# A change to a kernel

A Trainium2 kernel in raw Bass. Each change is traced through the code before it is run; then its result is given, and at the end why.

## The inputs

From the reference program:

~~~python
kernel_name = 'mk_gnn_resnorm_d4_gnn_r64_39b743'
~~~

The reference program's inputs, by name, type and shape:

~~~text
x: float32 [50000, 128]
src: int32 [25000]
dst: int32 [25000]
edge_weight: float32 [25000]
edge_weight1: float32 [25000, 1]
L0_gnn_W_edge: float32 [257, 128]
L0_gnn_b_edge: float32 [128]
L0_gnn_W_node: float32 [256, 128]
L0_gnn_b_node: float32 [128]
L1_gnn_q_w0: float32 [128, 128]
L1_gnn_q_b0: float32 [128]
L1_gnn_k_w0: float32 [128, 128]
L1_gnn_k_b0: float32 [128]
L1_gnn_v_w0: float32 [128, 128]
L1_gnn_v_b0: float32 [128]
L1_gnn_s_w0: float32 [128, 128]
L1_gnn_s_b0: float32 [128]
L1_gnn_q_w1: float32 [128, 128]
L1_gnn_q_b1: float32 [128]
L1_gnn_k_w1: float32 [128, 128]
L1_gnn_k_b1: float32 [128]
L1_gnn_v_w1: float32 [128, 128]
L1_gnn_v_b1: float32 [128]
L1_gnn_s_w1: float32 [128, 128]
L1_gnn_s_b1: float32 [128]
L2_gnn_W_l: float32 [128, 128]
L2_gnn_b_l: float32 [128]
L2_gnn_W_r: float32 [128, 128]
L2_gnn_b_r: float32 [128]
L2_gnn_W_e: float32 [1, 128]
L2_gnn_att: float32 [4, 32]
L2_gnn_bias: float32 [128]
L2_gnn_ln_w: float32 [128]
L2_gnn_ln_b: float32 [128]
L3_gnn_W: float32 [128, 128]
~~~

## The kernel

This version passes the check below. Parts that the changes do not touch are left out, as marked.

~~~python
from contextlib import ExitStack
import concourse.bass as bass
from concourse import mybir
from concourse.alu_op_type import AluOpType as ALU
F32 = mybir.dt.float32
BF16 = mybir.dt.bfloat16
I32 = mybir.dt.int32
U8 = mybir.dt.uint8
ACT = mybir.ActivationFunctionType
AX_X = mybir.AxisListType.X
P = 128
NODES, EDGES = 50000, 25000
# ... lines 13 to 27 left out
        self.slot = c % 2
        self.half = i + (c - c % 2) // 2
# ... lines 30 to 48 left out
def wait(eng, sem, value):
    if not (isinstance(value, int) and value <= 0):
        eng.wait_ge(sem, value)
def quarters(ap):
    return [ap[:, P * j:P * (j + 1)] for j in range(TILE // P)]
# ... lines 54 to 70 left out
def setup(nc, io, h):
    with ExitStack() as ctx:
        ctx.enter_context(nc.cleanup_on_exit())
        sem = lambda name: nc.alloc_semaphore(name)
# ... lines 75 to 207 left out
def norm_scale(nc, act, h, g, a, b, var, lnv, rstd, var_ready, lnv_ready, rstd_ready, out_ready):
    act.wait_ge(var_ready, g.n + 1)
    wait(act, rstd_ready, g.n)
    nc.scalar.activation(lnv[:, 4 * a:4 * b], var[:, g.slot, 4 * a:4 * b], ACT.Ln, bias=h.eps[:, :],
                         scale=1.0 / P).then_inc(lnv_ready, 1)
    act.wait_ge(lnv_ready, g.n + 1)
    wait(act, out_ready, g.n - 1)
    nc.scalar.activation(rstd[:, g.slot, 4 * a:4 * b], lnv[:, 4 * a:4 * b], ACT.Exp,
                         scale=-0.5).then_inc(rstd_ready, 1)
def norm_apply(nc, dve, t, g, a, b, cen, rstd, xo, rstd_ready, out_ready, node_stored, edge_stored):
    dve.wait_ge(rstd_ready, g.n + 1)
    free_of_stores(dve, t, g, a, b, node_stored, edge_stored)
    scale = rstd[:, g.slot, 4 * a:4 * b].rearrange("p (b o) -> p b o", o=1).to_broadcast([P, 4 * (b - a), P])
    nc.vector.tensor_tensor(by_row(xo[:, g.slot, a:b, :].rearrange("p b n -> p (b n)")),
                            by_row(cen[:, g.slot, a:b, :].rearrange("p b n -> p (b n)")),
                            scale, ALU.mult).then_inc(out_ready, 1)
def free_of_stores(eng, t, g, a, b, node_stored, edge_stored):
    if a == 0:
        wait(eng, node_stored[g.slot], 16 * g.half)
    if b == 3:
        e = Tile(g.i, g.c - 1)
        wait(eng, edge_stored[e.slot], 16 * e.half)
def store_group(sp, g, a, b, t, table, xo, out_ready, node_stored, edge_stored):
    if not g:
        return
    sp.wait_ge(out_ready, g.n + 1)
    if a == 0:
        sp.dma_start(node_rows(table, g.n), xo[:, g.slot, 0:2, :]).then_inc(node_stored[g.slot], 16)
    if b == 3:
        e = Tile(g.i, g.c - 1)
        sp.dma_start(edge_rows(table, e.n), by_row(xo[:, g.slot, 2, :])).then_inc(edge_stored[e.slot], 16)
def all_stored(sp, node_stored, edge_stored):
    for s in range(2):
        sp.wait_ge(node_stored[s], 16 * STEPS // 2)
        sp.wait_ge(edge_stored[s], 16 * STEPS // 2)
def layer0(nc, io, h):
    with ExitStack() as ctx:
        ctx.enter_context(nc.cleanup_on_exit())
        sem = lambda name: nc.alloc_semaphore("e_" + name)
        sb = lambda name, shape, dt=F32: ctx.enter_context(nc.sbuf_tensor(name, shape, dt))
        bank = lambda name: ctx.enter_context(nc.psum_tensor(name, [P, TILE], F32))
# ... lines 249 to 253 left out
        xn, xnT = sb("xn", [P, 2, 2, TILE]), sb("xnT", [P, 2, 2, TILE])
# ... lines 255 to 258 left out
        var, lnv, rstd = sb("var", [P, 2, 12]), sb("lnv", [P, 12]), sb("rstd", [P, 2, 12])
# ... lines 260 to 263 left out
        psE = [bank(f"psE{k}") for k in range(2)]
        src_landed, dst_landed, node_landed, erow_landed, found_landed, node_stored, edge_stored = [
            [sem(f"{n}{s}") for s in range(2)] for n in
            ("src_landed", "dst_landed", "node_landed", "erow_landed", "found_landed", "node_stored", "edge_stored")]
        (starts, ix_ready, found_kept, turned, turned_sb, erow_zero, z_ready, z01_ready, msg_ready, red_ready,
         yn_ready, ye_ready, yn01_ready, ye01_ready, lrn_ready, lre_ready, tn_ready, te_ready,
         en_ready, ee_ready, cn_ready, ce_ready, sq_ready, var_ready, lnv_ready, rstd_ready, out_ready) = map(sem, (
# ... lines 271 to 276 left out
        def _(pool):
            def step(t):
                now, last = t.tile(0), t.tile(1)
                if now:
                    s = now.slot
                    wait(pool, found_landed[s], 128 * now.half)
                    wait(pool, src_landed[s], 64 * now.half)
                    wait(pool, dst_landed[s], 64 * now.half)
# ... lines 285 to 298 left out
                if last:
                    pool.wait_ge(found_landed[last.slot], 128 * (last.half + 1))
# ... lines 301 to 305 left out
        def _(sp):
            sp.wait_ge(erow_zero, 1)
            def step(t):
                now, (g, a, b) = t.tile(0), t.group(2)
                if now:
                    s = now.slot
                    wait(sp, turned, 4 * now.n - 4)
                    sp.dma_start(xn[:, s, :, :], node_rows(x0, now.n)).then_inc(node_landed[s], 16)
# ... lines 314 to 319 left out
        def _(pe):
            def turn(k, now, rows, landed, count):
                pe.wait_ge(landed, count)
                wait(pe, turned_sb, 4 * now.n + k - 1)
                for o, x in zip(quarters(psT[k % 2]), quarters(rows)):
                    ins = nc.tensor.transpose(o, x, h.w["ident"][:, :])
                ins.then_inc(turned, 1)
            def centred(dst, src):
                for o, x in zip(quarters(dst), quarters(src)):
                    ins = nc.tensor.matmul(o, x, h.w["center"][:, :], start=True, stop=True)
                return ins
            def step(t):
                now, last = t.tile(0), t.tile(1)
                if now:
# ... lines 334 to 337 left out
                    turn(3, now, xn[:, s, 1, :], node_landed[s], 16 * (now.half + 1))
# ... lines 339 to 344 left out
                if now:
                    pe.wait_ge(turned_sb, 4 * now.n + 2)
                    pe.wait_ge(erow_landed[s], 16 * (now.half + 1))
# ... lines 348 to 352 left out
                    for b in range(2):
                        pe.wait_ge(turned_sb, 4 * now.n + 3 + b)
# ... lines 355 to 358 left out
                        nc.tensor.matmul(psY[b][:, :], h.w["w_node"][:, :], xnT[:, s, b, :],
                                         start=True, stop=True).then_inc(yn_ready, 1)
                if last:
                    pe.wait_ge(te_ready, last.n + 1)
                    wait(pe, cn_ready, 2 * last.n + 1)
                    centred(psE[0], tT[:, 2, :]).then_inc(ee_ready, 1)
                if now:
                    for b in range(2):
# ... lines 367 to 371 left out
                        centred(psE[b], tT[:, b, :]).then_inc(en_ready, 1)
            run_steps(pe, 1, step)
        @block.scalar
        def _(act):
            nc.scalar.preload_act_table_set(LN_EXP)
            def step(t):
                now, last, (g, a, b) = t.tile(0), t.tile(1), t.group(1)
                if now:
                    s = now.slot
                    for k, dst in enumerate((xsT[:, s, :], xdT[:, s, :], xnT[:, s, 0, :], xnT[:, s, 1, :])):
# ... lines 382 to 388 left out
                        nc.scalar.activation(dst, psT[k % 2][:, :], ACT.Copy).then_inc(turned_sb, 1)
                if last:
                    act.wait_ge(ye_ready, last.n + 1)
                    wait(act, lre_ready, last.n)
                    nc.scalar.activation(y01[:, 2, :], psY[0][:, :], ACT.Identity, bias=h.x01b_node[:, :],
                                         scale=0.01).then_inc(ye01_ready, 1)
                if g:
                    norm_scale(nc, act, h, g, a, b, var, lnv, rstd, var_ready, lnv_ready, rstd_ready, out_ready)
                if now:
                    act.wait_ge(z_ready, now.n + 1)
                    wait(act, msg_ready, now.n)
                    nc.scalar.activation(z01[:, :], psZ[:, :], ACT.Identity, bias=h.x01b_edge[:, :],
                                         scale=0.01).then_inc(z01_ready, 1)
                    for k in range(2):
                        act.wait_ge(yn_ready, 2 * now.n + 1 + k)
                        wait(act, lrn_ready, 2 * now.n - 1 + k)
                        nc.scalar.activation(y01[:, k, :], psY[k][:, :], ACT.Identity, bias=h.x01b_node[:, :],
                                             scale=0.01).then_inc(yn01_ready, 1)
                g, a, b = t.group(0)
                if g:
                    wait(act, out_ready, g.n - 1)
                if last:
                    act.wait_ge(ee_ready, last.n + 1)
                    nc.scalar.activation(cen[:, g.slot, 2, :], psE[0][:, :], ACT.Copy).then_inc(ce_ready, 1)
                if now:
                    for k in range(2):
                        act.wait_ge(en_ready, 2 * now.n + 1 + k)
                        nc.scalar.activation(cen[:, g.slot, k, :], psE[k][:, :], ACT.Copy).then_inc(cn_ready, 1)
                if g:
# ... lines 418 to 421 left out
                    wait(act, var_ready, g.n)
# ... lines 423 to 425 left out
        def _(dve):
            nc.vector.memset(erow[:, :, :], 0.0).then_inc(erow_zero, 1)
            def step(t):
                now, last, (g, a, b) = t.tile(0), t.tile(1), t.group(1)
                if g:
                    norm_sum(nc, dve, g, a, b, sq, var, sq_ready, var_ready, rstd_ready)
# ... lines 432 to 442 left out
                if last:
                    dve.wait_ge(lre_ready, last.n + 1)
                    wait(dve, ee_ready, last.n)
                    nc.vector.tensor_tensor(tT[:, 2, :], lr[:, 2, :], xdT[:, last.slot, :],
                                            ALU.add).then_inc(te_ready, 1)
                if now:
# ... lines 449 to 452 left out
                    nc.vector.tensor_tensor_scan(red[:, s, :], h.cont[:, bass.ds(now.n * TILE, TILE)], msg[:, :],
                                                 first, ALU.mult, ALU.add).then_inc(red_ready, 1)
# ... lines 455 to 459 left out
                    for k in range(2):
                        dve.wait_ge(lrn_ready, 2 * now.n + 1 + k)
                        wait(dve, en_ready, 2 * now.n - 1 + k)
                        nc.vector.tensor_tensor(tT[:, k, :], lr[:, k, :], xnT[:, s, k, :], ALU.add).then_inc(tn_ready, 1)
                if g:
                    norm_apply(nc, dve, t, g, a, b, cen, rstd, xo, rstd_ready, out_ready, node_stored, edge_stored)
            run_steps(dve, 2, step)
def gather_pair(nc, pool, h, now, table, ix, ix_ready, starts, xs, xd, src_landed, dst_landed, turned, per_step):
    s = now.slot
    wait(pool, src_landed[s], 64 * now.half)
    wait(pool, dst_landed[s], 64 * now.half)
# ... lines 471 to 474 left out
    for k, (rows, landed) in enumerate(((xs, src_landed), (xd, dst_landed))):
        for j in range(4):
            at = bass.IndirectOffsetOnAxis(ap=ix[:, s, 4 * k + j:4 * k + j + 1], axis=0)
            pool.indirect_dma_start(out=quarters(rows[:, s, :])[j], out_offset=None, in_=table,
                                    in_offset=at).then_inc(landed[s], 16)
def conv(nc, io, h, layer):
    with ExitStack() as ctx:
        ctx.enter_context(nc.cleanup_on_exit())
        tag = f"c{layer}_"
        sem = lambda name: nc.alloc_semaphore(tag + name)
        sb = lambda name, shape, dt=F32: ctx.enter_context(nc.sbuf_tensor(tag + name, shape, dt))
        bank = lambda name: ctx.enter_context(nc.psum_tensor(tag + name, [P, TILE], F32))
        table, result = (io["x1"], io["h1"]) if layer == 0 else (io["h1"], io["x2"])
        w_q, w_k, w_v = (h.w[f"{k}{layer}"] for k in "qkv")
        w_s = h.w["s0"] if layer == 0 else h.s1c
        to_rows = h.w["ident"] if layer == 0 else h.w["center"]
        s_bias = h.s_b0 if layer == 0 else h.s_b1c
        b_q, b_k, b_v = h.col(f"q_b{layer}"), h.col(f"k_b{layer}"), h.b_vs[:, layer:layer + 1]
# ... lines 493 to 495 left out
        xn, xnT = sb("xn", [P, 2, 2, TILE]), sb("xnT", [P, 2, 2, TILE])
        q, kq = sb("q", [P, TILE]), sb("kq", [P, TILE])
        m = sb("m", [P, 2, TILE + 1])
        drop, dropm, c, u, p = (sb(n, [P, TILE]) for n in ("drop", "dropm", "c", "u", "p"))
        pv, den, num = sb("pv", [P, TILE]), sb("den", [P, 2, TILE]), sb("num", [P, 2, TILE])
        lnd, rden, agg = (sb(n, [P, TILE]) for n in ("lnd", "rden", "agg"))
        pre, xo = sb("pre", [P, 2, 3, TILE]), sb("xo", [P, 2, 3, TILE])
        xe = None if layer else sb("xe", [P, 2, TILE])
        x1r = sb("x1r", [P, 2, 3, TILE]) if layer else None
        sq = sb("sq", [P, 3, TILE]) if layer else None
        var, lnv, rstd = sb("var", [P, 2, 12]), sb("lnv", [P, 12]), sb("rstd", [P, 2, 12])
        psT = [bank(f"psT{k}") for k in range(2)]
        psQ, psV, psA = bank("psQ"), bank("psV"), bank("psA")
        psE = [bank(f"psE{k}") for k in range(3)]
        src_landed, dst_landed, node_landed, x1n_landed, x1e_landed, node_stored, edge_stored = [
            [sem(f"{n}{s}") for s in range(2)] for n in
            ("src_landed", "dst_landed", "node_landed", "x1n_landed", "x1e_landed", "node_stored", "edge_stored")]
        (starts, starts_sp, ix_ready, turned, turned_sb, q_ready, q_sb, k_ready, v_ready, kq_ready, a_ready, carry_ready, m_ready,
         drop_ready, dropm_ready, c_ready, u_ready, p_ready, pv_ready, den_ready, num_ready, lnd_ready, rden_ready,
         agg_ready, en_ready, ee_ready, oute_ready, pren_ready, pree_ready, sq_ready, var_ready, lnv_ready, rstd_ready,
         out_ready) = map(sem, (
             "starts", "starts_sp", "ix_ready", "turned", "turned_sb", "q_ready", "q_sb", "k_ready", "v_ready", "kq_ready", "a_ready",
             "carry_ready", "m_ready", "drop_ready", "dropm_ready", "c_ready", "u_ready", "p_ready", "pv_ready",
             "den_ready", "num_ready", "lnd_ready", "rden_ready", "agg_ready", "en_ready", "ee_ready", "oute_ready",
             "pren_ready", "pree_ready", "sq_ready", "var_ready", "lnv_ready", "rstd_ready", "out_ready"))
# ... lines 521 to 528 left out
        def _(sp):
            def step(t):
                now, last, (g, a, b) = t.tile(0), t.tile(1), t.group(2)
                if now:
                    s = now.slot
                    wait(sp, turned, 4 * now.n - 4)
                    sp.dma_start(xn[:, s, :, :], node_rows(table, now.n)).then_inc(node_landed[s], 16)
                if layer:
                    u0 = t.group(0)[0]
                    if u0:
                        wait(sp, pren_ready, 2 * u0.n - 2)
# ... lines 540 to 542 left out
                    if now:
                        sp.dma_start(x1r[:, u0.slot, 0:2, :], node_rows(io["x1"], now.n)).then_inc(x1n_landed[now.slot], 16)
                    if last:
                        sp.dma_start(by_row(x1r[:, u0.slot, 2, :]),
                                     edge_rows(io["x1"], last.n)).then_inc(x1e_landed[last.slot], 16)
                if layer:
                    store_group(sp, g, a, b, t, result, xo, out_ready, node_stored, edge_stored)
                    return
                if last:
                    sp.wait_ge(out_ready, last.n + 1)
                    sp.dma_start(node_rows(result, last.n), xo[:, last.slot, 0:2, :]).then_inc(node_stored[last.slot], 16)
                old = t.tile(3)
                if old:
                    sp.wait_ge(oute_ready, old.n + 1)
                    sp.dma_start(edge_rows(result, old.n), by_row(xe[:, old.slot, :])).then_inc(edge_stored[old.slot], 16)
            run_steps(sp, 3, step)
            all_stored(sp, node_stored, edge_stored)
        @block.tensor
        def _(pe):
            def turn(k, now, rows, landed, count):
                pe.wait_ge(landed, count)
                wait(pe, turned_sb, 4 * now.n + k - 1)
# ... lines 565 to 597 stand in the diff
                    for o, x, y in zip(quarters(psE[2]), quarters(agg), quarters(xdT[:, last.slot, :])):
                        nc.tensor.matmul(o, x, to_rows[:, :], start=True, stop=False)
                        ins = nc.tensor.matmul(o, y, w_s[:, :], start=False, stop=True)
                    ins.then_inc(ee_ready, 1)
            run_steps(pe, 1, step)
        @block.scalar
        def _(act):
            nc.scalar.preload_act_table_set(LN_EXP)
            def step(t):
                now, last, old, (g, a, b) = t.tile(0), t.tile(1), t.tile(2), t.group(1)
                if now:
                    s = now.slot
                    for k, dst in enumerate((xsT[:, s, :], xdT[:, s, :])):
                        act.wait_ge(turned, 4 * now.n + k + 1)
                        if k == 0:
                            wait(act, v_ready, now.n - 1)
                        else:
                            wait(act, ee_ready, now.n - 1)
                        nc.scalar.activation(dst, psT[k][:, :], ACT.Copy).then_inc(turned_sb, 1)
                if layer and g:
                    if a == 0:
                        act.wait_ge(pren_ready, 2 * g.n + 2)
                    if b == 3:
# ... lines 621 to 630 stand in the diff
                    nc.scalar.activation(c[:, :], dropm[:, :], ACT.Exp).then_inc(c_ready, 1)
                    act.wait_ge(u_ready, last.n + 1)
# ... lines 633 to 648 stand in the diff
                    nc.scalar.activation(lnd[:, :], den[:, last.slot, :], ACT.Ln).then_inc(lnd_ready, 1)
                    act.wait_ge(lnd_ready, last.n + 1)
                    wait(act, agg_ready, last.n)
                    nc.scalar.activation(rden[:, :], lnd[:, :], ACT.Exp, scale=-1.0).then_inc(rden_ready, 1)
                if now and not layer:
                    act.wait_ge(pren_ready, 2 * now.n + 2)
                    wait(act, node_stored[s], 16 * now.half)
                    nc.scalar.activation(xo[:, s, 0:2, :], pre[:, s, 0:2, :], ACT.Relu).then_inc(out_ready, 1)
            run_steps(act, 2, step)
        @block.vector
        def _(dve):
            nc.vector.memset(m[:, 0, 0:1], 0.0).then_inc(carry_ready, 1)
            def step(t):
                now, last, (g, a, b) = t.tile(0), t.tile(1), t.group(1)
                if last:
                    s = last.slot
                    dve.wait_ge(a_ready, last.n + 1)
                    dve.wait_ge(carry_ready, last.n + 1)
                    here = bass.ds(last.n * TILE, TILE)
                    nc.vector.tensor_tensor_scan(m[:, s, 1:TILE + 1], h.far[:, here], psA[:, :], m[:, s, 0:1],
                                                 ALU.add, ALU.max).then_inc(m_ready, 1)
                    dve.wait_ge(m_ready, last.n + 1)
# ... lines 671 to 678 left out
                                                   op0=ALU.min, op1=ALU.add).then_inc(dropm_ready, 1)
                    wait(dve, drop_ready, last.n)
                    nc.vector.tensor_copy(m[:, 1 - s, 0:1], m[:, s, TILE:TILE + 1]).then_inc(carry_ready, 1)
                if layer and g:
                    norm_sum(nc, dve, g, a, b, sq, var, sq_ready, var_ready, rstd_ready)
                if last:
                    dve.wait_ge(p_ready, last.n + 1)
                    wait(dve, num_ready, last.n)
                    nc.vector.scalar_tensor_tensor(out=pv[:, :], in0=psV[:, :], scalar=b_v, in1=p[:, :],
                                                   op0=ALU.add, op1=ALU.mult).then_inc(pv_ready, 1)
                    first = isinstance(last.n, int) and last.n == 0
                    dve.wait_ge(c_ready, last.n + 1)
                    wait(dve, lnd_ready, last.n - 1)
                    wait(dve, den_ready, last.n)
                    nc.vector.tensor_tensor_scan(den[:, s, :], c[:, :], p[:, :],
                                                 0.0 if first else den[:, 1 - s, TILE - 1:TILE],
                                                 ALU.mult, ALU.add).then_inc(den_ready, 1)
                    dve.wait_ge(pv_ready, last.n + 1)
                    wait(dve, agg_ready, last.n - 1)
                    wait(dve, num_ready, last.n)
                    nc.vector.tensor_tensor_scan(num[:, s, :], c[:, :], pv[:, :],
                                                 0.0 if first else num[:, 1 - s, TILE - 1:TILE],
                                                 ALU.mult, ALU.add).then_inc(num_ready, 1)
                if layer and g:
                    norm_apply(nc, dve, t, g, a, b, pre, rstd, xo, rstd_ready, out_ready, node_stored, edge_stored)
                if now and not layer:
                    wait(dve, out_ready, now.n - 1)
                    for k in range(2):
                        dve.wait_ge(en_ready, 2 * now.n + 1 + k)
                        nc.vector.tensor_tensor(by_row(pre[:, now.slot, k, :]), by_row(psE[k][:, :]),
                                                s_bias[:, :].rearrange("p (o f) -> p o f", o=1).to_broadcast([P, 4, P]),
                                                ALU.add).then_inc(pren_ready, 1)
                if now:
                    dve.wait_ge(k_ready, now.n + 1)
                    dve.wait_ge(q_sb, now.n + 1)
                    wait(dve, a_ready, now.n)
                    nc.vector.scalar_tensor_tensor(out=kq[:, :], in0=psQ[:, :], scalar=b_k, in1=q[:, :],
                                                   op0=ALU.add, op1=ALU.mult).then_inc(kq_ready, 1)
                if last:
                    dve.wait_ge(rden_ready, last.n + 1)
                    dve.wait_ge(num_ready, last.n + 1)
                    wait(dve, ee_ready, last.n)
                    nc.vector.tensor_tensor(agg[:, :], num[:, last.slot, :], rden[:, :], ALU.mult).then_inc(agg_ready, 1)
                g, a, b = t.group(0)
                if g and layer:
                    wait(dve, out_ready, g.n - 1)
                    for k in range(a, b):
                        if k < 2:
                            dve.wait_ge(en_ready, 2 * now.n + 1 + k)
                            dve.wait_ge(x1n_landed[now.slot], 16 * (now.half + 1))
                        else:
                            dve.wait_ge(ee_ready, last.n + 1)
                            dve.wait_ge(x1e_landed[last.slot], 16 * (last.half + 1))
                        nc.vector.tensor_tensor(pre[:, g.slot, k, :], psE[k][:, :], x1r[:, g.slot, k, :],
                                                ALU.add).then_inc(pren_ready if k < 2 else pree_ready, 1)
            run_steps(dve, 2 if layer else 1, step)
def layer2(nc, io, h):
    with ExitStack() as ctx:
        ctx.enter_context(nc.cleanup_on_exit())
        sem = lambda name: nc.alloc_semaphore("g_" + name)
        sb = lambda name, shape, dt=F32: ctx.enter_context(nc.sbuf_tensor("g_" + name, shape, dt))
        bank = lambda name: ctx.enter_context(nc.psum_tensor("g_" + name, [P, TILE], F32))
        table = io["x2"]
        ix = sb("ix", [P, 2, 8], I32)
        xs, xd = sb("xs", [P, 2, TILE]), sb("xd", [P, 2, TILE])
        xsT, xdT = sb("xsT", [P, 2, TILE]), sb("xdT", [P, 2, TILE])
        xn, xnT = sb("xn", [P, 2, 2, TILE]), sb("xnT", [P, 2, 2, TILE])
        erow = sb("erow", [P, 2, TILE])
# ... lines 747 to 751 left out
        den, num = sb("den", [P, 2, TILE]), sb("num", [P, 2, TILE])
        rden, agg = sb("rden", [P, TILE]), sb("agg", [P, TILE])
# ... lines 754 to 757 left out
        var, lnv, rstd = ([sb(f"{n}{k}", [P, 12]) for k in range(3)] for n in ("var", "lnv", "rstd"))
        psT = [bank(f"psT{k}") for k in range(2)]
        psZ, psY, psV, psS, psA, psE = (bank(n) for n in ("psZ", "psY", "psV", "psS", "psA", "psE"))
        psF, psG = (psE, psT[1], psT[0]), (psT[1], psT[0], psE)
        (src_landed, dst_landed, node_landed, erow_landed, far_landed, x2n_landed, x2e_landed, node_stored,
         edge_stored, out_stored) = [[sem(f"{n}{s}") for s in range(2)] for n in (
             "src_landed", "dst_landed", "node_landed", "erow_landed", "far_landed", "x2n_landed", "x2e_landed",
             "node_stored", "edge_stored", "out_stored")]
        (starts, starts_sp, ix_ready, turned, turned_sb, erow_zero, z_ready, zs_ready, z02_ready, zs02_ready, zl_ready, zsl_ready,
         y_ready, v_ready, s_ready, a_ready, as_ready, lself_ready, top_ready, carry_ready, m_ready, drop_ready,
         dropm_ready, u_ready, us_ready, c_ready, p_ready, ps_ready, both_ready, pv_ready, pvs_ready, ptot_ready,
         den_ready, num_ready, lnd_ready, rden_ready, agg_ready, gn_ready, ge_ready, en_ready, ee_ready, pre1n_ready,
         pre1e_ready, n1_ready, n1n_turned, n1e_turned, affn_ready, affe_ready, fn_ready, fe_ready, pre2n_ready,
         pre2e_ready, x3_ready, x4_ready) = map(sem, (
             "starts", "starts_sp", "ix_ready", "turned", "turned_sb", "erow_zero", "z_ready", "zs_ready", "z02_ready",
             "zs02_ready", "zl_ready", "zsl_ready", "y_ready", "v_ready", "s_ready", "a_ready", "as_ready",
             "lself_ready", "top_ready", "carry_ready", "m_ready", "drop_ready", "dropm_ready", "u_ready", "us_ready",
             "c_ready", "p_ready", "ps_ready", "both_ready", "pv_ready", "pvs_ready", "ptot_ready", "den_ready",
             "num_ready", "lnd_ready", "rden_ready", "agg_ready", "gn_ready", "ge_ready", "en_ready", "ee_ready",
             "pre1n_ready", "pre1e_ready", "n1_ready", "n1n_turned", "n1e_turned", "affn_ready", "affe_ready",
             "fn_ready", "fe_ready", "pre2n_ready", "pre2e_ready", "x3_ready", "x4_ready"))
        sq_ready, var_ready, lnv_ready, rstd_ready = ([sem(f"{n}{k}") for k in range(3)] for n in (
            "sq_ready", "var_ready", "lnv_ready", "rstd_ready"))
        block = ctx.enter_context(nc.Block())
        @block.gpsimd
        def _(pool):
            def step(t):
                now, old, (g, a, _) = t.tile(0), t.tile(2), t.group(4)
# ... lines 786 to 788 left out
                if old:
                    pool.wait_ge(m_ready, old.n + 1)
                    pool.wait_ge(lself_ready, old.n + 1)
                    wait(pool, ps_ready, old.n)
                    nc.gpsimd.tensor_tensor(us[:, :], lself[:, :], m[:, old.slot, 1:TILE + 1],
                                            ALU.subtract).then_inc(us_ready, 1)
                    pool.wait_ge(ps_ready, old.n + 1)
                    pool.wait_ge(p_ready, old.n + 1)
                    wait(pool, den_ready, old.n)
                    nc.gpsimd.tensor_tensor(both[:, :], p[:, :], ps[:, :], ALU.add).then_inc(both_ready, 1)
                if g and a == 0:
                    pool.wait_ge(rstd_ready[2], g.n + 1)
                    pool.wait_ge(x3_ready, g.n + 1)
                    wait(pool, out_stored[g.slot], 16 * g.half)
                    nc.gpsimd.tensor_tensor(by_row(x4o[:, g.slot, :, :].rearrange("p b n -> p (b n)")),
                                            by_row(x3o[:, g.slot, 0:2, :].rearrange("p b n -> p (b n)")),
                                            rstd[2][:, 0:8].rearrange("p (b o) -> p b o", o=1).to_broadcast([P, 8, P]),
                                            ALU.mult).then_inc(x4_ready, 1)
            run_steps(pool, 4, step)
        @block.sync
        def _(sp):
            sp.wait_ge(erow_zero, 1)
            def step(t):
                now, last, (g0, _, _), (g2, a2, b2), (g3, a3, b3) = (
                    t.tile(0), t.tile(1), t.group(0), t.group(3), t.group(4))
                if now:
                    s = now.slot
                    wait(sp, turned, 4 * now.n - 4)
                    sp.dma_start(xn[:, s, :, :], node_rows(table, now.n)).then_inc(node_landed[s], 16)
# ... lines 818 to 834 left out
                store_group(sp, g2, a2, b2, t, io["x3"], x3o, x3_ready, node_stored, edge_stored)
# ... lines 836 to 839 left out
            all_stored(sp, node_stored, edge_stored)
# ... lines 841 to 843 left out
        def _(pe):
            def turned_rows(dst, src):
                for o, x in zip(quarters(dst), quarters(src)):
                    ins = nc.tensor.transpose(o, x, h.w["ident"][:, :])
                return ins
            def centred(dst, src):
                for o, x in zip(quarters(dst), quarters(src)):
                    ins = nc.tensor.matmul(o, x, h.w["center"][:, :], start=True, stop=True)
                return ins
            def step(t):
                now, last, (g, a, b) = t.tile(0), t.tile(1), t.group(1)
                before, _, before_b = t.group(2)
                if now:
                    s = now.slot
                    for k, (rows, landed) in enumerate(((xs, src_landed), (xd, dst_landed))):
                        pe.wait_ge(landed[s], 64 * (now.half + 1))
                        wait(pe, pre1n_ready, 2 * now.n - k)
                        turned_rows(psT[k], rows[:, s, :]).then_inc(turned, 1)
                    pe.wait_ge(turned_sb, 4 * now.n + 2)
                    pe.wait_ge(erow_landed[s], 16 * (now.half + 1))
# ... lines 864 to 870 left out
                    pe.wait_ge(node_landed[s], 16 * (now.half + 1))
                    for k in range(2):
                        turned_rows(psT[k], xn[:, s, k, :]).then_inc(turned, 1)
# ... lines 874 to 876 left out
                    for k, (ps_, read) in enumerate(((psZ, zl_ready), (psY, zsl_ready))):
                        pe.wait_ge(turned_sb, 4 * now.n + 3 + k)
                        pe.wait_ge(read, now.n + 1)
                        nc.tensor.matmul(ps_[:, :], h.w["w_l"][:, :], xnT[:, s, k, :],
                                         start=True, stop=True).then_inc(y_ready, 1)
                    pe.wait_ge(lself_ready, now.n + 1)
                    nc.tensor.matmul(psA[:, :], h.att_m[:, :], zl[:, :], start=True, stop=True).then_inc(a_ready, 1)
# ... lines 884 to 887 left out
                if g:
                    pe.wait_ge(n1_ready, g.n + 1)
                    for k in range(a, b):
# ... lines 891 to 894 left out
                        else:
                            if now:
                                pe.wait_ge(turned_sb, 4 * now.n + 3 + k)
# ... lines 898 to 907 left out
                if now:
                    for k in range(2):
# ... lines 910 to 914 left out
                        centred(psG[k], gT[:, k, :]).then_inc(en_ready, 1)
                if last:
                    pe.wait_ge(ge_ready, last.n + 1)
                    pe.wait_ge(pre2n_ready, 2 * g.n + 1)
                    centred(psG[2], gT[:, 2, :]).then_inc(ee_ready, 1)
            run_steps(pe, 2, step)
        @block.scalar
        def _(act):
            nc.scalar.preload_act_table_set(LN_EXP)
            def step(t):
                now, last = t.tile(0), t.tile(1)
                (g1, a1, b1), (g2, a2, b2), (g3, a3, b3) = (t.group(k) for k in (1, 2, 3))
                if now:
                    s = now.slot
                    for k, dst in enumerate((xsT[:, s, :], xdT[:, s, :])):
                        act.wait_ge(turned, 4 * now.n + k + 1)
                        wait(act, v_ready if k == 0 else s_ready, now.n - 1)
                        nc.scalar.activation(dst, psT[k][:, :], ACT.Copy).then_inc(turned_sb, 1)
                if g1:
# ... lines 934 to 937 left out
                    wait(act, var_ready[0], g1.n)
                    nc.scalar.activation(sq1[:, a1:b1, :], pre1[:, a1:b1, :], ACT.Square).then_inc(sq_ready[0], 1)
                if now:
                    for ps_, ready, count_ready, bias, dst, read in (
# ... lines 942 to 945 left out
                        nc.scalar.activation(dst[:, :], ps_[:, :], ACT.Identity, bias=bias[:, :],
                                             scale=0.2).then_inc(count_ready, 1)
                nc.scalar.preload_act_table_set(LN_EXP)
                if last:
                    act.wait_ge(dropm_ready, last.n + 1)
                    wait(act, num_ready, last.n)
# ... lines 952 to 959 left out
                if now:
                    for k in range(2):
                        act.wait_ge(turned, 4 * now.n + k + 3)
                        wait(act, y_ready, 2 * now.n - 3 + k)
                        nc.scalar.activation(xnT[:, s, k, :], psT[k][:, :], ACT.Copy).then_inc(turned_sb, 1)
                for k, g, a, b, used, eps in ((0, g1, a1, b1, n1_ready, h.eps), (1, g2, a2, b2, x3_ready, h.eps),
                                              (2, g3, a3, min(b3, 2), x4_ready, h.eps4)):
                    if g and a < b:
                        act.wait_ge(var_ready[k], g.n + 1)
                        wait(act, rstd_ready[k], g.n)
                        nc.scalar.activation(lnv[k][:, 4 * a:4 * b], var[k][:, 4 * a:4 * b], ACT.Ln,
                                             bias=eps[:, :], scale=1.0 / P).then_inc(lnv_ready[k], 1)
                        act.wait_ge(lnv_ready[k], g.n + 1)
                        wait(act, used, g.n)
                        nc.scalar.activation(rstd[k][:, 4 * a:4 * b], lnv[k][:, 4 * a:4 * b], ACT.Exp,
                                             scale=-0.5).then_inc(rstd_ready[k], 1)
                if last:
                    act.wait_ge(den_ready, last.n + 1)
                    wait(act, agg_ready, last.n)
                    nc.scalar.activation(rden[:, :], den[:, last.slot, :], ACT.Ln,
                                         bias=h.den_eps[:, :]).then_inc(lnd_ready, 1)
                    act.wait_ge(lnd_ready, last.n + 1)
                    nc.scalar.activation(rden[:, :], rden[:, :], ACT.Exp, scale=-1.0).then_inc(rden_ready, 1)
# ... lines 983 to 992 left out
                if now:
                    for k, ps_ in enumerate((psZ, psY)):
                        act.wait_ge(y_ready, 2 * now.n + 1 + k)
                        wait(act, en_ready, 2 * now.n - 1 + k)
                        nc.scalar.activation(gT[:, k, :], ps_[:, :], ACT.Gelu, bias=h.bl_out[:, :],
                                             scale=1.0 / (1.0 + DEN_EPS)).then_inc(gn_ready, 1)
                if last:
                    act.wait_ge(agg_ready, last.n + 1)
                    wait(act, ee_ready, last.n)
                    nc.scalar.activation(gT[:, 2, :], agg[:, :], ACT.Gelu, bias=h.col("g_bias")).then_inc(ge_ready, 1)
                if g2 and a2 == 0:
                    act.wait_ge(x3_ready, g2.n + 1)
                    wait(act, var_ready[2], g2.n)
                    nc.scalar.activation(sq3[:, :, :], x3o[:, g2.slot, 0:2, :], ACT.Square).then_inc(sq_ready[2], 1)
                if g1:
# ... lines 1008 to 1011 left out
                    wait(act, var_ready[1], g1.n)
# ... lines 1013 to 1015 left out
        def _(dve):
            def sums(k, g, a, b, sq):
                if g and a < b:
                    dve.wait_ge(sq_ready[k], g.n + 1)
                    wait(dve, rstd_ready[k], g.n)
                    nc.vector.tensor_reduce(var[k][:, 4 * a:4 * b], by_row(sq[:, a:b, :].rearrange(
                        "p b n -> p (b n)")), AX_X, ALU.add).then_inc(var_ready[k], 1)
            nc.vector.memset(erow[:, :, :], 0.0).then_inc(erow_zero, 1)
            nc.vector.memset(m[:, 0, 0:1], 0.0).then_inc(carry_ready, 1)
            def scaled(k, g, dst, src, a, b, ready):
                dve.wait_ge(rstd_ready[k], g.n + 1)
                scale = rstd[k][:, 4 * a:4 * b].rearrange("p (b o) -> p b o", o=1).to_broadcast([P, 4 * (b - a), P])
                nc.vector.tensor_tensor(by_row(dst.rearrange("p b n -> p (b n)")),
                                        by_row(src.rearrange("p b n -> p (b n)")), scale, ALU.mult).then_inc(ready, 1)
            def step(t):
                now, last = t.tile(0), t.tile(1)
                (g0, a0, b0), (g1, a1, b1), (g2, a2, b2), (g3, a3, b3) = (t.group(k) for k in range(4))
                if last:
                    s = last.slot
                    dve.wait_ge(a_ready, last.n + 1)
# ... lines 1036 to 1064 left out
                if now:
                    dve.wait_ge(as_ready, now.n + 1)
                    dve.wait_ge(far_landed[now.slot], 16 * (now.half + 1))
# ... lines 1068 to 1071 left out
                if last:
                    dve.wait_ge(p_ready, last.n + 1)
                    wait(dve, ptot_ready, last.n)
                    nc.vector.scalar_tensor_tensor(out=pv[:, :], in0=psV[:, :], scalar=h.col("b_l"), in1=p[:, :],
                                                   op0=ALU.add, op1=ALU.mult).then_inc(pv_ready, 1)
# ... lines 1077 to 1128 left out
def layer3(nc, io, h):
    with ExitStack() as ctx:
        ctx.enter_context(nc.cleanup_on_exit())
        sem = lambda name: nc.alloc_semaphore("f_" + name)
        sb = lambda name, shape, dt=F32: ctx.enter_context(nc.sbuf_tensor("f_" + name, shape, dt))
        bank = lambda name: ctx.enter_context(nc.psum_tensor("f_" + name, [P, TILE], F32))
# ... lines 1135 to 1140 left out
        var, lnv, rstd = sb("var", [P, 4]), sb("lnv", [P, 4]), sb("rstd", [P, 4])
        xo = sb("xo", [P, 2, TILE])
        psT = [bank(f"psT{k}") for k in range(2)]
        psY, psE = bank("psY"), bank("psE")
# ... lines 1145 to 1152 left out
        def _(pool):
            def step(t):
                now, old = t.tile(0), t.tile(2)
# ... lines 1156 to 1187 left out
        def _(pe):
            def step(t):
                now, last = t.tile(0), t.tile(1)
                if now:
# ... lines 1192 to 1194 left out
                    for o, x in zip(quarters(psT[s]), quarters(xs[:, s, :])):
                        ins = nc.tensor.transpose(o, x, h.w["ident"][:, :])
# ... lines 1197 to 1202 left out
                    for o, x in zip(quarters(psE), quarters(reluT)):
                        ins = nc.tensor.matmul(o, x, h.w["center"][:, :], start=True, stop=True)
# ... lines 1205 to 1269 left out
        h.avg = square("avg")
# ... lines 1271 to 1343 left out
~~~

## The check

Each version is built for the chip and then run in the instruction-level simulator with its race detector on. The run must end, and the outputs must be finite and agree with the reference within bounds. A version can fail by a data race, a semaphore race, a deadlock, NaN or inf, wrong values, a read of memory that it has not written, or a refusal by the build. The simulator fills memory that was never written with NaN and refuses most reads of bytes that still belong to an earlier tile.

## Change 1, to the kernel above

~~~diff
--- before.py
+++ after.py
@@ -565,33 +565,34 @@
                 for o, x in zip(quarters(psT[k % 2]), quarters(rows)):
                     ins = nc.tensor.transpose(o, x, h.w["ident"][:, :])
                 ins.then_inc(turned, 1)
+            def own_rows(now, k):
+                pe.wait_ge(turned_sb, 4 * now.n + 3 + k)
+                wait(pe, pren_ready, 2 * now.n - 1 + k)
+                for o, x in zip(quarters(psE[k]), quarters(xnT[:, now.slot, k, :])):
+                    ins = nc.tensor.matmul(o, x, w_s[:, :], start=True, stop=not layer)
+                    if layer:
+                        ins = nc.tensor.matmul(o, h.avg[:, :], s_bias[:, :], start=False, stop=True)
+                ins.then_inc(en_ready, 1)
             def step(t):
                 now, last = t.tile(0), t.tile(1)
                 if now:
                     s = now.slot
                     turn(0, now, xs[:, s, :], src_landed[s], 64 * (now.half + 1))
                     turn(1, now, xd[:, s, :], dst_landed[s], 64 * (now.half + 1))
-                    turn(2, now, xn[:, s, 0, :], node_landed[s], 16 * (now.half + 1))
-                    turn(3, now, xn[:, s, 1, :], node_landed[s], 16 * (now.half + 1))
                     pe.wait_ge(turned_sb, 4 * now.n + 2)
                     wait(pe, kq_ready, now.n)
                     nc.tensor.matmul(psQ[:, :], w_q[:, :], xdT[:, s, :], start=True, stop=True).then_inc(q_ready, 1)
-                    for k in range(2):
-                        pe.wait_ge(turned_sb, 4 * now.n + 3 + k)
-                        wait(pe, pren_ready, 2 * now.n - 1 + k)
-                        for o, x in zip(quarters(psE[k]), quarters(xnT[:, s, k, :])):
-                            ins = nc.tensor.matmul(o, x, w_s[:, :], start=True, stop=not layer)
-                            if layer:
-                                ins = nc.tensor.matmul(o, h.avg[:, :], s_bias[:, :], start=False, stop=True)
-                        ins.then_inc(en_ready, 1)
+                    turn(2, now, xn[:, s, 0, :], node_landed[s], 16 * (now.half + 1))
+                    turn(3, now, xn[:, s, 1, :], node_landed[s], 16 * (now.half + 1))
                     pe.wait_ge(q_sb, now.n + 1)
                     nc.tensor.matmul(psQ[:, :], w_k[:, :], xsT[:, s, :], start=True, stop=True).then_inc(k_ready, 1)
                     wait(pe, pv_ready, now.n)
                     nc.tensor.matmul(psV[:, :], w_v[:, :], xsT[:, s, :], start=True, stop=True).then_inc(v_ready, 1)
-                if now:
+                    own_rows(now, 0)
                     pe.wait_ge(kq_ready, now.n + 1)
                     wait(pe, u_ready, now.n)
                     nc.tensor.matmul(psA[:, :], h.w["heads8"][:, :], kq[:, :], start=True, stop=True).then_inc(a_ready, 1)
+                    own_rows(now, 1)
                 if last:
                     pe.wait_ge(agg_ready, last.n + 1)
                     wait(pe, pree_ready if layer else oute_ready, last.n)
@@ -621,10 +622,6 @@
                         act.wait_ge(pree_ready, g.n)
                     wait(act, var_ready, g.n)
                     nc.scalar.activation(sq[:, a:b, :], pre[:, g.slot, a:b, :], ACT.Square).then_inc(sq_ready, 1)
-                if old and not layer:
-                    act.wait_ge(ee_ready, old.n + 1)
-                    wait(act, edge_stored[old.slot], 16 * old.half)
-                    nc.scalar.activation(xe[:, old.slot, :], psE[2][:, :], ACT.Relu).then_inc(oute_ready, 1)
                 if last:
                     act.wait_ge(dropm_ready, last.n + 1)
                     wait(act, num_ready, last.n)
@@ -633,16 +630,20 @@
                     wait(act, pv_ready, last.n)
                     wait(act, den_ready, last.n)
                     nc.scalar.activation(p[:, :], u[:, :], ACT.Exp).then_inc(p_ready, 1)
-                if layer and g:
-                    norm_scale(nc, act, h, g, a, b, var, lnv, rstd, var_ready, lnv_ready, rstd_ready, out_ready)
-                if now:
+                if old and not layer:
+                    act.wait_ge(ee_ready, old.n + 1)
+                    wait(act, edge_stored[old.slot], 16 * old.half)
+                    nc.scalar.activation(xe[:, old.slot, :], psE[2][:, :], ACT.Relu).then_inc(oute_ready, 1)
+                if now:
+                    act.wait_ge(q_ready, now.n + 1)
+                    wait(act, kq_ready, now.n)
+                    nc.scalar.activation(q[:, :], psQ[:, :], ACT.Identity, bias=b_q).then_inc(q_sb, 1)
                     for k in range(2):
                         act.wait_ge(turned, 4 * now.n + k + 3)
                         wait(act, en_ready, 2 * now.n - 3 + k)
                         nc.scalar.activation(xnT[:, s, k, :], psT[k][:, :], ACT.Copy).then_inc(turned_sb, 1)
-                    act.wait_ge(q_ready, now.n + 1)
-                    wait(act, kq_ready, now.n)
-                    nc.scalar.activation(q[:, :], psQ[:, :], ACT.Identity, bias=b_q).then_inc(q_sb, 1)
+                if layer and g:
+                    norm_scale(nc, act, h, g, a, b, var, lnv, rstd, var_ready, lnv_ready, rstd_ready, out_ready)
                 if last:
                     act.wait_ge(den_ready, last.n + 1)
                     wait(act, rden_ready, last.n)
~~~

### Trace

1. Diff by hunk, all in `conv`.
 - PE: a helper `own_rows(now, k)` replaces the inline loop that wrote `psE[k]` from `xnT[:, s, k, :]` and raised `en_ready`. `turn(2)` and `turn(3)` (banks `psT[0]`, `psT[1]`) move behind the q matmul. `own_rows(now, 0)` stands after the v matmul, `own_rows(now, 1)` after the `psA` matmul.
 - ACT, removal: the `xe` Relu (`psE[2]`, `oute_ready`) leaves its place before the `last` block.
 - ACT, insertion: that Relu stands after the `p` Exp. The `q` activation goes before the two `xnT` copies, and `norm_scale` goes after them.
 - Pool, SP and DVE streams are unchanged. No shape, tile or semaphore is new.

2. PE order after the change, with n = `now.n`: turn 0, turn 1, wait `turned_sb` 4n+2 and `kq_ready` n, q matmul (`q_ready` n+1), turn 2, turn 3, wait `q_sb` n+1, k matmul, v matmul, own_rows 0, wait `kq_ready` n+1, `psA` matmul, own_rows 1, then the `last` block.
 The helper takes `now.slot` and `k` as the loop did. Its wait values are the same: `4 * now.n + 3 + k` and `2 * now.n - 1 + k`. Operands are the same matmuls, SBUF in and PSUM out, so legality does not move.

3. Moved transposes. Does turn 2 overwrite `psT[0]` before ACT copied it to `xsT`? Its wait is `4 * now.n + k - 1` with k=2, so 4n+1, which the first ACT copy raises. Turn 3 waits 4n+2. For n=0 these are 1 and 2. The q matmul had already waited for 4n+2, so both are met on arrival. The SP load of `xn` waits `turned` at 4n-4, meaning every turn through tile n-2; the same slot was read last by tile n-2. That bank and that buffer are safe.

4. ACT against PE on the q exchange. ACT now waits `q_ready` n+1 before the `xnT` copies. The PE raises `q_ready` after turns 0 and 1 and `kq_ready` n, none of which needs the `xnT` copies of tile n. The PE then issues turns 2 and 3 and waits `q_sb` n+1, which ACT raises after `q_ready`. ACT's copies then wait `turned` 4n+3 and 4n+4, both already issued. No cycle forms there.
 `wait(act, en_ready, 2 * now.n - 3 + k)` guards `xnT[s, k]` against tile n-2: its own_rows k raises `en_ready` to 2(n-2)+1+k, which is 2n-3+k. The count matches, since own_rows 0 and 1 still increment in the order k=0, k=1.

5. The moved `xe` Relu, layer 0. It waits `ee_ready` at old.n+1, with old = n-2, that is n-1. The same step's `xdT` copy already waited for `ee_ready` n-1. The PE overwrites `psE[2]` for tile n-1 only after `oute_ready` n-1, which this Relu raises. Its `edge_stored` wait moves with it. Before it now stand ACT waits for `dropm_ready`, `num_ready`, `u_ready`, `pv_ready` and `den_ready` of tile n-1 or older; the first needs `a_ready` n, raised in the PE's step n-1. Nothing there needs the Relu.

6. The `psA` wait. The old code, with the own-rows loop before `q_sb`, raised `en_ready` to 2n+1 and 2n+2 before the PE waited `pe.wait_ge(kq_ready, now.n + 1)`. Now the second increment comes after that wait. Who raises `kq_ready`, and what does that engine wait for first?
 DVE: `dve.wait_ge(k_ready, now.n + 1)`, `dve.wait_ge(q_sb, now.n + 1)`, then `scalar_tensor_tensor(out=kq...)` with `.then_inc(kq_ready, 1)`. In the same step, ahead of that in DVE program order, stands `if now and not layer:` with `for k in range(2): dve.wait_ge(en_ready, 2 * now.n + 1 + k)`. For k=1 the value is 2n+2.

7. Run it for layer 0, first trip, n=0, with no `last`.
 - DVE: the memset of `m`, then `out_ready` at -1 is skipped by the `wait` helper. For k=0 it waits `en_ready` 1.
 - PE: q matmul, turns 2 and 3, k matmul after `q_sb` 1, v matmul, own_rows(0) after `turned_sb` 3: `en_ready` = 1.
 - DVE: the add of `psE[0]` gives `pren_ready` 1; then it waits `en_ready` 2.
 - PE: waits `kq_ready` 1. It is 0, and only the `kq` instruction raises it, standing behind the DVE's blocked wait.
 - own_rows(1), the only source of `en_ready` 2, stands behind the PE's wait.
 Could either engine pass its wait? The waits are instructions of each engine's own stream, and the Trainium skill says each engine has its own program counter and that the TensorE queue only pulls weight loads ahead, while matmuls start in program order. So the matmuls of own_rows(1) cannot go first, and the DVE queue is strict FIFO. The two wait on each other for ever.

8. Is the printed code sure to run with layer 0? `conv` picks `table, result = (io["x1"], io["h1"]) if layer == 0 else (io["h1"], io["x2"])`; layer 1 reads `h1`, which the layer 0 call produces. The call site is left out, yet the second layer has no input without it. A wait that is met early by another increment is also excluded: `en_ready` is raised in `own_rows` only, and the left-out lines of `conv` printed around it are pool code and a few DVE lines in the `last` block, absent at n=0.

9. Layer 1 for comparison. There the pre-add is in the last DVE block (`if g and layer:`), after the `kq` instruction, so `en_ready` 2n+2 may come after `kq_ready` n+1 without a cycle. `norm_scale` moved behind the `xnT` copies on ACT: the DVE's `norm_apply` waits `rstd_ready` before `kq` n, and `norm_scale` needs `var_ready`, the q exchange and turns 2 and 3 of tile n, none of them behind `kq` n. The PE's q matmul waits only `kq_ready` n, from the step before. That part does close, so the new order suits layer 1 alone.

10. Weighing. The moved transposes, the q exchange and the Relu keep their guards. The cycle of step 7 is on printed lines, arises in the first tile of the layer 0 convolution and does not depend on timing: DVE holds `kq` behind `en_ready` 2, PE holds the source of `en_ready` 2 behind `kq_ready` 1. No race comes before it on what is printed. The forecast is a deadlock.

Verdict before the run: it deadlocks (chance of passing: 2 in 100).

### Result

The version deadlocked.

~~~text
DeadlockException: Deadlock detected!
simulate(): machine quiescent with 31 timeline(s) still parked — deadlock:
  core 0 I-2465: parked on SemWait { wait: SyncWait { sync_type: semaphore, id: 117, ant_name: Some("c0_turned"), wait_mode: sem_ge_imm, wait_value: Some(6), wait_reg: None }, receive_overhead_ns: 8 }
  core 0 I-2668: parked on SemWait { wait: SyncWait { sync_type: semaphore, id: 147, ant_name: Some("c0_out_ready"), wait_mode: sem_ge_imm, wait_value: Some(1), wait_reg: None }, receive_overhead_ns: 0 }
  core 0 I-2815: parked on SemWait { wait: SyncWait { sync_type: semaphore, id: 123, ant_name: Some("c0_kq_ready"), wait_mode: sem_ge_imm, wait_value: Some(1), wait_reg: None }, receive_overhead_ns: 29 }
  core 0 I-3289: parked on SemWait { wait: SyncWait { sync_type: semaphore, id: 141, ant_name: Some("c0_pren_ready"), wait_mode: sem_ge_imm, wait_value: Some(2), wait_reg: None }, receive_overhead_ns: 8 }
[cut]
~~~

## Trying a fix

Step 7 found this: `c0_kq_ready` 1 is the PE's wait before `psA`, `c0_pren_ready` 2 the ACT output Relu, and `c0_out_ready` 1 SP's first store. `c0_turned` 6 is likely a Pool wait. The DVE's `en_ready` 2 is not shown; the message is cut. `own_rows(now, 1)` must precede the `kq_ready` wait.

~~~diff
--- before.py
+++ after.py
@@ -590,8 +590,8 @@
                     nc.tensor.matmul(psV[:, :], w_v[:, :], xsT[:, s, :], start=True, stop=True).then_inc(v_ready, 1)
                     own_rows(now, 0)
+                    own_rows(now, 1)
                     pe.wait_ge(kq_ready, now.n + 1)
                     wait(pe, u_ready, now.n)
                     nc.tensor.matmul(psA[:, :], h.w["heads8"][:, :], kq[:, :], start=True, stop=True).then_inc(a_ready, 1)
-                    own_rows(now, 1)
                 if last:
                     pe.wait_ge(agg_ready, last.n + 1)
~~~

`en_ready` reaches 2n+2 before the PE waits for `kq_ready` n+1, so the DVE can pass both adds and issue `kq`. The moved call needs only `turned_sb` 4n+4, raised by ACT after q, and `pren_ready` 2n from the previous tile. The order of the `en_ready` increments and every count stay the same. The q exchange, the later Relu and `norm_scale` remain moved; a second fault in left-out lines is the remaining, small risk. Chance of passing: 93 in 100.

The patched version passed the check.

The run confirms that the deadlock is gone and nothing else fails; it does not name the parked `c0_turned` instruction, whose Pool reading was a guess at left-out lines. The patch cures the cycle but gives up own_rows 1 behind the `psA` matmul, in layer 1 too, where the printed waits close no cycle with that order; no run shown reached layer 1 with it. "must precede" is false: in layer 0, `kq` ahead of the DVE's `pren_ready` adds also breaks the cycle. The patched version was not run on a chip.

## Why change 1 failed

The rule comes from the code: two in-order streams each wait for an increment that stands behind the other's wait. In the kernel before change 1 the PE issued both `en_ready` increments before it waited for that tile's `kq_ready`, which protected the DVE order. A chip (not run) would hang too: the Trainium skill lists unsatisfiable semaphore waits as a cause of hangs.

The trace in hindsight. The forecast of a deadlock was right, decided by steps 6 and 7.

Step 9 is false in "the PE's q matmul waits only `kq_ready` n": `pe.wait_ge(turned_sb, 4 * now.n + 2)` precedes it too, as step 2 lists. The layer 1 conclusion survives, because turns 0 and 1 and their copies do not wait for that tile's `kq`.

Step 8 is false in "are pool code and a few DVE lines": lines 540 to 542 are left out of SP's stream, and 493 to 495 stand before the streams. Its claims about the call site and the raisers of `en_ready` rested on unseen lines; the `c0_` names settle that layer 0 runs, and the patched version, which moves only `own_rows(now, 1)`, ends, which bears out the cycle of steps 6 and 7.

To carry over. When an instruction that raises a semaphore is moved behind a wait on its engine, find which engine satisfies that wait and check, for each layer's branch, whether its stream first waits, directly or through another engine, for the moved increment.
